# A change to a kernel

A Trainium2 kernel in raw Bass for eight cores. Each change is traced through the code before it is run; then its result is given, and at the end why.

## The inputs

From the reference program:

~~~python
kernel_name = 'mk_perceiver_d1_seqx_r4_0a1b65'
~~~

The reference program's inputs, by name, type and shape, before any split over the cores:

~~~text
x: float32 [8, 64, 256]
ctx_1024: float32 [8, 1601, 256]
L0_xattn_Wq: float32 [256, 256]
L0_xattn_Wk: float32 [256, 256]
L0_xattn_Wv: float32 [256, 256]
L0_xattn_gru_wih: float32 [768, 256]
L0_xattn_gru_whh: float32 [768, 256]
L0_xattn_gru_bih: float32 [768]
L0_xattn_gru_bhh: float32 [768]
L0_xattn_slot_norm_w: float32 [256]
L0_xattn_input_norm_w: float32 [256]
L0_attn_Wq: float32 [256, 1024]
L0_attn_Wkv: float32 [256, 2048]
L0_attn_Wout: float32 [1024, 256]
L0_attn_b_out: float32 [256]
L0_attn_pos_emb: float32 [64, 64]
L0_ffn_gate_w: float32 [256, 8]
L0_ffn_gate_up_w: float32 [8, 256, 1024]
L0_ffn_down_w: float32 [8, 512, 256]
~~~

## The kernel

This version passes the check below. Parts that the changes do not touch are left out, as marked.

~~~python
from contextlib import ExitStack
import numpy as np
import concourse.bass as bass
from concourse import mybir
ALU = mybir.AluOpType
ACT = mybir.ActivationFunctionType
AX_X = mybir.AxisListType.X
F32 = mybir.dt.float32
F16 = mybir.dt.float16
I16 = mybir.dt.int16
P = 128
WS = 64.0
MAGIC = 12582912.0
FAR = 1e9
HIGH = ((0, 0), (1, 0))
LOW = ((0, 1),)
PASSES = HIGH + LOW
ITERS = 3
BITS = (32, 16, 8, 4, 2)
ALL_BITS = sum(BITS)
def perceiver_program(nc, d, shapes):
    N, D, M, H, DH, E, F = shapes
    C = D // P
    MT = M // P + 1
    MR = MT - 1
    TAIL = M - MR * P
    EMPTY = (TAIL + 31) // 32 * 32
    G = 3 * D
    GC = G // P
# ... lines 30 to 36 stand in the diff
            return ctx.enter_context(nc.sbuf_tensor(name, shape, dt))
        def sem(name):
            return ctx.enter_context(nc.semaphore(name))
        bank = ctx.enter_context(nc.psum_tensor("bank", [P, 8, 512], F32))
# ... lines 41 to 59 left out
        GU, DN = 2 * F * C, F // P * D
        arena1 = sb("arena1", [P, 2 * (GU + DN)])
        X = arena1[:, 0:MT * C * (P + 1)].rearrange("p (t c n) -> p t c n", t=MT, c=C)
        sizes2 = dict(XT16=MT * P * C, wqk=4 * D, wv=C * D, wihT=C * G, whhT=C * G, A16=C * D, wih16=C * G,
                      whh16=C * G)
# ... lines 65 to 69 left out
        XT16 = at["XT16"].bitcast(F16).rearrange("p (a c m) -> p a c m", a=2, c=C)
# ... lines 71 to 77 left out
        A32 = sb("A32", [P, C, D])
        cols = sb("cols", [P, 2 * C + 2 * GC])
        iw_row = sb("iw_row", [P, D])
# ... lines 81 to 83 left out
        ms = sb("ms", [P, MT])
        ms_eps = sb("ms_eps", [P, MT])
        rinv = sb("rinv", [P, MT])
        h32 = sb("h32", [P, ITERS + 1, C * N])
        h_ws = sb("h_ws", [P, C * N])
        h16 = sb("h16", [P, ITERS + 1, 2, C, N], F16)
# ... lines 90 to 103 stand in the diff
        rz = sb("rz", [P, 2 * C, N])
        cand = sb("cand", [P, C * N])
        new = sb("new", [P, C * N])
        keep = sb("keep", [P, C * N])
        mix = sb("mix", [P, C * N])
        zh = sb("zh", [P, C * N])
        g1 = sb("g1", [P, C * N])
# ... lines 111 to 118 stand in the diff
        kT = sb("kT", [P, KC, N])
        pos_tab = sb("pos_tab", [P, N])
        restart = sb("restart", [P, KC, N])
        one_down = sb("one_down", [P, KC, N + 1])
        gu_early = sb("gu_early", [P, LATE, C, C, 2, FH])
        dn_early = sb("dn_early", [P, LATE, F // P, C, P])
        flat_of = [aqk32[:].rearrange("p w c n -> p (w c n)"), arena1[:], arena1[:, GU + DN:],
                   aqk16[:].bitcast(F32).rearrange("p w a c n -> p (w a c n)")]
# ... lines 127 to 134 left out
        def over(words, dt=F32):
            nonlocal base
            part = arena2[:, base:base + words]
            base += words
            return part if dt == F32 else part.bitcast(dt)
# ... lines 140 to 171 left out
        in_x, in_const, in_wqk, in_cols, in_iw, in_wv, in_wih, in_whh = (
            sem(n) for n in ("in_x", "in_const", "in_wqk", "in_cols", "in_iw", "in_wv", "in_wih", "in_whh"))
        in_X = [sem(f"in_X{k}") for k in range(3)]
        in_aqk, in_av, in_wo, in_pos, in_bo, in_gw = (
            sem(n) for n in ("in_aqk", "in_av", "in_wo", "in_pos", "in_bo", "in_gw"))
        in_ex = [sem(f"in_ex{e}") for e in range(E)]
# ... lines 178 to 186 stand in the diff
            sim_full gate_tanh gate_made pads_made tab_made moved picked up_done down_part cope_added
            logit_done p_exp p_done aT_full aT_done
            o_full y_full x3T_done logits_full e2_in e2_out
            up_full th_done sg_done hid_done hT_full hT_done down_done y_done mask_made step""".split()
# ... lines 191 to 200 stand in the diff
         logit_done, p_exp, p_done, aT_full,
         aT_done, o_full, y_full, x3T_done, logits_full, e2_in, e2_out,
# ... lines 203 to 216 stand in the diff
        QP, KP = ([bank[:, 2 * w + g, 0:HN] for g in range(2)] for w in range(2))
        SIM = [bank[:, 4 + g, 0:HN].rearrange("p (t n) -> p t n", n=N) for g in range(2)]
        EP = [bank[:, 6 + g, 0:HN].rearrange("p (t n) -> p t n", n=N) for g in range(2)]
        VP = bank[:, 0, :]
        AT = [bank[:, 2 + g, 0:2 * P] for g in range(2)]
        O = [[bank[:, b, 0:HN // 2] for b in pair] for pair in ((0, 1), (5, 6))]
        Y = bank[:, 4, 0:P]
        UPS = 3
# ... lines 225 to 234 stand in the diff
               for g, (t0, t1) in enumerate(pairs)]
        block = ctx.enter_context(nc.Block())
# ... lines 237 to 242 stand in the diff
            sp.wait_ge(tail_clear, 1)
            sp.dma_start(X[0:TAIL, MR, :, 0:P], d["ctx_tail"]).then_inc(in_X[2], 16)
            sp.dma_start(at["wv"], d["wv"]).then_inc(in_wv, 16)
            sp.dma_start(at["wihT"], d["wihT"]).then_inc(in_wih, 16)
            sp.dma_start(at["whhT"], d["whhT"]).then_inc(in_whh, 16)
            sp.dma_start(aqk32[:], d["aqk"]).then_inc(in_aqk, 16)
            sp.dma_start(av[:], d["av"]).then_inc(in_av, 16)
            sp.dma_start(pos_tab[:], d["pos"]).then_inc(in_pos, 16)
            for h in range(C):
                sp.dma_start(bo[h * N:(h + 1) * N, :], d["bo"][h].broadcast_to([N, P])).then_inc(in_bo, 16)
            sp.dma_start(gw[:], d["gw"]).then_inc(in_gw, 16)
            sp.dma_start(wo[:], d["wo"]).then_inc(in_wo, 16)
            for e in range(E):
                if e == LATE:
                    sp.wait_ge(aw_lo, 2 * C)
                elif e == LATE + 1:
                    sp.wait_ge(h_ready, ITERS + 1)
                elif e == LATE + 3:
                    sp.wait_ge(k_proj, 2)
                sp.dma_start(gu_of(e), d["gu"][e]).then_inc(in_ex[e], 16)
                sp.dma_start(dn_of(e), d["dn"][e]).then_inc(in_ex[e], 16)
            sp.wait_ge(y_done, 1)
            sp.dma_start(d["out"], y_out[:]).then_inc(stored, 16)
            sp.wait_ge(stored, 16)
        @block.gpsimd
        def _(pool):
# ... lines 269 to 276 stand in the diff
            pool.memset(restart[:], -FAR).then_inc(pool_made, 1)
            pool.wait_ge(pool_made, 4)
            pool.memset(one_down[:, :, 0:1], -FAR).then_inc(pool_made, 1)
# ... lines 280 to 284 left out
            def low_weights(k):
                w, c = divmod(k, C)
                pool.wait_ge(aw_hi, k + 1)
# ... lines 288 to 314 stand in the diff
                        low_weights(k)
            ln_scale(1)
            ln_scale(2)
        @block.scalar
# ... lines 319 to 325 stand in the diff
                act.activation(XT16[:, 0, :, t0 * P:t1 * P], XTP[g], ACT.Copy).then_inc(XT_hi, 1)
            def square_rows(t0, t1):
                for t in range(t0, t1):
                    ins = act.activation(junk[:, t].rearrange("p (c n) -> p c n", c=C), X[:, t, :, 0:P], ACT.Square,
                                         accum_out=ms[:, t:t + 1])
                ins.then_inc(ssq_act, 1)
            for c in range(C):
                act.wait_ge(A_scaled, c + 1)
                act.activation(A16[:, 0, c], A32[:, c], ACT.Copy).then_inc(A_hi, 1)
            def high_hh(c):
                act.wait_ge(in_whh, 16)
                act.activation(whh16[:, 0, c], whhT[:, c], ACT.Copy, scale=WS).then_inc(hh_hi, 1)
            def high_ih(c):
                act.wait_ge(ih_full, c + 1)
                act.wait_ge(iw_scaled, 2)
                act.activation(wih16[:, 0, c, 0:512], FOLD[c][0], ACT.Copy, scale=iw_ws[:, c:c + 1])
                act.activation(wih16[:, 0, c, 512:G], FOLD[c][1], ACT.Copy,
                               scale=iw_ws[:, c:c + 1]).then_inc(ih_hi, 1)
# ... lines 344 to 355 stand in the diff
                act.activation(aqk32[:, w, c], aqk32[:, w, c], ACT.Copy, scale=WS).then_inc(aw_scaled, 1)
                act.wait_ge(aw_scaled, k + 1)
                act.activation(aqk16[:, w, 0, c], aqk32[:, w, c], ACT.Copy).then_inc(aw_hi, 1)
# ... lines 359 to 384 stand in the diff
                    act.wait_ge(shifted, 2 * s + k + 1)
                    act.activation(e32[:, t0:t1], e32[:, t0:t1], ACT.Exp,
                                   scale=float(D) ** -0.5).then_inc(exp_done, 1)
                    if s == 0 and k == 0:
# ... lines 389 to 395 stand in the diff
                    for c in range(1, C):
                        high_ih(c)
                    for c in range(C):
# ... lines 399 to 401 left out
                act.wait_ge(uT_full, s + 1)
                act.activation(u16[:, 0], T, ACT.Copy).then_inc(u_hi, 1)
                act.wait_ge(r_full, s + 1)
                act.activation(rz[:, 0:C], R.rearrange("p (c n) -> p c n", n=N), ACT.Tanh,
                               scale=0.5 / WS).then_inc(r_tanh, 1)
                act.wait_ge(z_full, s + 1)
                act.activation(rz[:, C:2 * C], Z.rearrange("p (c n) -> p c n", n=N), ACT.Tanh,
                               scale=0.5 / WS).then_inc(z_tanh, 1)
                act.wait_ge(n_sum, s + 1)
                act.activation(new[:], cand[:], ACT.Tanh, scale=1.0 / WS).then_inc(n_tanh, 1)
            act.wait_ge(ln_turned, 2)
            act.activation(xT16[:, 0], T, ACT.Copy).then_inc(x_split_hi, 1)
            for g in range(2):
                act.wait_ge(q_proj, g + 1)
                act.activation(qT[:, hv[g]], QP[g].rearrange("p (t n) -> p t n", n=N), ACT.Copy,
                               scale=1.0 / WS).then_inc(q_taken, 1)
            def half_gates(g):
                act.wait_ge(sim_full, g + 1)
                act.activation(gate[:, hv[g]], SIM[g], ACT.Tanh, scale=0.5).then_inc(gate_tanh, 1)
            def both_tables(g):
                act.activation(tab[:, 0, hv[g], 0:N], EP[g], ACT.Copy)
                act.activation(tab[:, 1, hv[g], 0:N], EP[g], ACT.Copy).then_inc(tab_made, 1)
# ... lines 424 to 427 left out
            act.activation(gate[:, hv[1]], gate[:, hv[1]], ACT.Copy, bias=-0.5, scale=0.5).then_inc(gate_made, 1)
            both_tables(1)
            def move(g, i):
                cur, first = i % 2, BITS[i]
                act.wait_ge(picked, 2 * i + g + 1)
                act.activation(tab[:, 1 - cur, hv[g], first:], tab[:, cur, hv[g], first:], ACT.Copy).then_inc(moved, 1)
# ... lines 434 to 436 left out
            act.activation(v32, VP, ACT.Copy).then_inc(v_taken, 1)
# ... lines 438 to 441 left out
            for t in range(HT4):
                ins = act.activation(lg[:, t], SIM[0][:, t], ACT.Exp, bias=hmax[:, t:t + 1], accum_out=hsum[:, t:t + 1])
            ins.then_inc(p_exp, 1)
            act.wait_ge(logit_done, 2)
            act.activation(lg[:, HT4:], lg[:, HT4:], ACT.Exp).then_inc(p_exp, 1)
            def take_turned(g):
                act.wait_ge(aT_full, g + 1)
                act.activation(aT[:, 2 * g:2 * g + 2], AT[g].rearrange("p (u n) -> p u n", u=2), ACT.Copy).then_inc(aT_done, 1)
            def take_heads(g):
                act.wait_ge(o_full, g + 1)
                act.activation(oT[:, 0, 2 * g:2 * g + 2], O[g][0].rearrange("p (u n) -> p u n", n=N),
                               ACT.Copy).then_inc(heads_done[g], 1)
# ... lines 454 to 458 left out
            act.activation(x3T, T, ACT.Copy).then_inc(x3T_done, 1)
            def take_hidden(e):
                act.wait_ge(hT_full, e + 1)
                act.activation(hidT[:, e % 2].rearrange("p c n -> p (c n)"), HT[e % 2], ACT.Copy).then_inc(hT_done, 1)
            for e in range(E):
# ... lines 464 to 466 left out
                act.activation(th[:, e % 2], UP[e % UPS][:, 0:FH], ACT.Tanh, scale=0.5).then_inc(th_done, 1)
                if e == 0:
                    act.wait_ge(e2_in, 1)
                    act.activation(top[:, 3:4], top[:, 2:3], ACT.Exp).then_inc(e2_out, 1)
# ... lines 471 to 475 left out
        def _(pe):
            def split(out, stat, mov, first, last, passes=PASSES):
                todo = [(c, a, b) for a, b in passes for c in range(C)]
                for i, (c, a, b) in enumerate(todo):
                    ins = pe.matmul(out, stat(a, c), mov(b, c), start=(first and i == 0),
                                    stop=(last and i == len(todo) - 1))
                return ins
            def idle(b, n):
                for _ in range(n):
                    pe.matmul(bank[:, b, :], idle16[:, 0:P], idle16[:], start=True, stop=True)
# ... lines 486 to 488 left out
            def ln_turn(n):
                pe.wait_ge(ln_done, n + 1)
                pe.transpose(T, xn[:], ident).then_inc(ln_turned, 1)
            pe.wait_ge(idle_made, 1)
            idle(2, 9)
# ... lines 494 to 496 left out
            for c in range(C):
                for o in range(C):
                    last = pe.matmul(bank[:, c, 0:D], wqk[:, 0, o, c * P:(c + 1) * P], wqk[:, 1, o],
                                     start=(o == 0), stop=(o == C - 1))
                last.then_inc(A_full, 1)
            ln_turn(0)
# ... lines 503 to 509 stand in the diff
                                         start=(o == 0), stop=(o == C - 1))
                last.then_inc(ih_full, 1)
            def query(s, passes, ready):
                pe.wait_ge(ready, s + 1)
                if s == 0:
                    pe.wait_ge(A_lo, C)
                for e in range(C):
                    last = split(Q[:, e * N:(e + 1) * N], lambda a, c: A16[:, a, c, e * P:(e + 1) * P],
                                 lambda b, c: h16[:, s, b, c], passes is HIGH and e == 0,
                                 passes is LOW and e == C - 1, passes)
                if passes is LOW:
# ... lines 521 to 527 stand in the diff
                    for t in range(t0, t1):
                        last = pe.transpose(XTP[g][:, c, (t - t0) * P:(t - t0 + 1) * P], X[:, t, c, 0:P], ident)
                last.then_inc(XT_full, 1)
            def state_squares(s):
                pe.wait_ge(hsq_done, s + 1)
                for c in range(C):
                    last = pe.matmul(HMS, hsq[:, c * N:(c + 1) * N], ones[:, 0:1], start=(c == 0), stop=(c == C - 1))
                last.then_inc(ms_full, 1)
            def spread_scale(s):
# ... lines 537 to 553 stand in the diff
                out, to, b0, wide = GATES[gate]
                if s == 0:
                    pe.wait_ge(ident16_done, 1)
                    pe.wait_ge(b_lo, 1)
                    pe.wait_ge(in_whh, 16)
                    pe.wait_ge(h_ws_done, 1)
                else:
                    pe.wait_ge(hh_lo, C)
                for part in range(2):
                    pe.matmul(out.rearrange("p (c n) -> p c n", n=N), ident16[:],
                              bias16[:, part, b0:b0 + wide].unsqueeze(2).broadcast_to([P, wide, N]),
                              start=(part == 0), stop=False)
                for g in range(C):
# ... lines 567 to 571 left out
                    else:
                        split(to[:, g * N:(g + 1) * N], lambda a, c: whh16[:, a, c, col:col + P],
                              lambda b, c: h16[:, s, b, c], False, False)
            def gates_of_update(s):
                def share(out, g0, passes, last):
                    for g in range(C):
                        col = (g0 + g) * P
                        ins = split(out[:, g * N:(g + 1) * N], lambda a, c: wih16[:, a, c, col:col + P],
                                    lambda b, c: u16[:, b, c * N:(c + 1) * N], False, last and g == C - 1, passes)
                    return ins
                pe.wait_ge(u_hi, s + 1)
                share(R, 0, HIGH, False)
                pe.wait_ge(u_lo, s + 1)
                share(R, 0, LOW, True).then_inc(r_full, 1)
                share(NX, 2 * C, PASSES, True).then_inc(n_full, 1)
                if s == 0:
                    gate_of_state(s, 1)
                share(Z, C, PASSES, True).then_inc(z_full, 1)
            def update(s):
# ... lines 591 to 629 stand in the diff
                    gate_of_state(s, 0)
                else:
                    idle(0, 4)
                pe.wait_ge(upd_done, s + 1)
                pe.transpose(T, upd[:], ident).then_inc(uT_full, 1)
# ... lines 635 to 637 left out
                else:
                    idle(0, 2)
                gates_of_update(s)
                idle(0, 6)
            pe.wait_ge(h_ready, ITERS + 1)
            pe.transpose(T, h32[:, ITERS], ident).then_inc(h_turned, 1)
            idle(0, 4)
            ln_means(1)
            idle(0, 7)
            ln_turn(1)
            idle(0, 3)
            pe.wait_ge(x_split_hi, 1)
            pe.wait_ge(x_split_lo, 1)
            pe.wait_ge(aw_lo, 2 * C)
            def project(w, out, g, done):
                for i, t in enumerate(range(g * HT4, (g + 1) * HT4)):
                    last = split(out[g][:, i * N:(i + 1) * N], lambda a, c: aqk16[:, w, a, c, t * P:(t + 1) * P],
# ... lines 655 to 681 left out
            idle(3, 22)
            pe.wait_ge(picked, 7)
            idle(3, 6)
            def into_scores(g, part, last=False):
# ... lines 686 to 710 left out
            def attend_heads(g):
                pe.wait_ge(aT_done, g + 1)
                for u in range(2):
                    for h in range(2):
                        for r in range(2):
                            rows, out = slice(r * N, (r + 1) * N), slice(h * DH, (h + 1) * DH)
                            first = ((2 * g + u) * 2 + h) * DH
# ... lines 718 to 766 left out
            for c in range(C):
                for h in range(C):
                    last = pe.matmul(bank[h * N:(h + 1) * N, 6, 128:128 + E], x3T[:, c * N:(c + 1) * N], gw[:, c],
# ... lines 770 to 781 left out
        def _(dve):
            steps = [0]
            def link(ins):
                steps[0] += 1
                ins.then_inc(step, 1)
# ... lines 787 to 790 left out
            def ln_apply(n, src):
                dve.wait_ge(ln_sums, n + 1)
                dve.tensor_tensor(ln_md[:, n, 0:1], ln_mv[:, n, 0:1], LN[:, 0:1], ALU.subtract)
# ... lines 794 to 798 left out
                dve.tensor_scalar(xn[:], src, ln_md[:, n, 1:2], ln_r[:, n:n + 1], ALU.subtract,
# ... lines 800 to 805 left out
            dve.wait_ge(in_iw, 16)
            dve.tensor_scalar(iw_row[:], iw_row[:], WS, None, ALU.mult).then_inc(iw_scaled, 1)
            dve.wait_ge(in_cols, 16)
            dve.tensor_scalar(iw_ws[:], cols[:, C:2 * C], WS, None, ALU.mult).then_inc(iw_scaled, 1)
            dve.wait_ge(iw_scaled, 2)
            for c in range(C):
                dve.wait_ge(A_full, c + 1)
                dve.scalar_tensor_tensor(A32[:, c], bank[:, c, 0:D], cols[:, c:c + 1], iw_row[:], ALU.mult,
                                         ALU.mult).then_inc(A_scaled, 1)
            dve.wait_ge(ln_turned, 1)
            dve.tensor_copy(h32[:, 0], T).then_inc(h_ready, 1)
            dve.tensor_scalar(h_ws[:], T, WS, None, ALU.mult).then_inc(h_ws_done, 1)
            dve.tensor_copy(h16[:, 0, 0].rearrange("p c n -> p (c n)"), T).then_inc(h16_hi, 1)
            dve.wait_ge(h_ready, 1)
            dve.wait_ge(h16_hi, 1)
            dve.tensor_tensor(h16[:, 0, 1].rearrange("p c n -> p (c n)"), h32[:, 0],
                              h16[:, 0, 0].rearrange("p c n -> p (c n)"), ALU.subtract).then_inc(h16_lo, 1)
# ... lines 823 to 910 stand in the diff
                dve.tensor_scalar(upd[:], U[:, 0:P], rden[:], None, ALU.mult).then_inc(upd_done, 1)
                dve.wait_ge(u_hi, s + 1)
                dve.tensor_tensor(u16[:, 1], T, u16[:, 0], ALU.subtract).then_inc(u_lo, 1)
            def new_state(s):
# ... lines 915 to 924 left out
                dve.scalar_tensor_tensor(h32[:, s + 1], zh[:], 0.5, mix[:], ALU.mult, ALU.add).then_inc(h_ready, 1)
                if s + 1 < ITERS:
                    flat = "p c n -> p (c n)"
                    dve.scalar_tensor_tensor(h16[:, s + 1, 0].rearrange(flat), zh[:], 0.5, mix[:], ALU.mult,
                                             ALU.add).then_inc(h16_hi, 1)
                    dve.wait_ge(h_ready, s + 2)
                    dve.wait_ge(h16_hi, s + 2)
                    dve.tensor_tensor(h16[:, s + 1, 1].rearrange(flat), h32[:, s + 1],
                                      h16[:, s + 1, 0].rearrange(flat), ALU.subtract).then_inc(h16_lo, 1)
            def biases():
# ... lines 935 to 938 left out
                link(dve.tensor_scalar(bias16[:, 0], bias32[:], WS, None, ALU.mult))
                dve.scalar_tensor_tensor(bias16[:, 1], bias32[:], WS, bias16[:, 0], ALU.mult, ALU.subtract).then_inc(b_lo, 1)
            def low_state_weights(c):
                dve.wait_ge(hh_hi, c + 1)
                dve.scalar_tensor_tensor(whh16[:, 1, c], whhT[:, c], WS, whh16[:, 0, c], ALU.mult,
                                         ALU.subtract).then_inc(hh_lo, 1)
            def low_context(g):
                t0, t1 = pairs[g]
                dve.wait_ge(XT_hi, g + 1)
# ... lines 948 to 979 stand in the diff
                        dve.wait_ge(ih_hi, c + 1)
                        dve.scalar_tensor_tensor(wih16[:, 1, c, 0:512], FOLD[c][0], iw_ws[:, c:c + 1],
                                                 wih16[:, 0, c, 0:512], ALU.mult, ALU.subtract)
                        dve.scalar_tensor_tensor(wih16[:, 1, c, 512:G], FOLD[c][1], iw_ws[:, c:c + 1],
                                                 wih16[:, 0, c, 512:G], ALU.mult, ALU.subtract).then_inc(ih_lo, 1)
                take_update(s)
                if s == 0:
                    low_state_weights(0)
                new_state(s)
            dve.wait_ge(h_turned, 1)
            link(dve.tensor_tensor(x1[:], x_in[:], T, ALU.add))
# ... lines 991 to 995 left out
            dve.tensor_tensor(xT16[:, 1], T, xT16[:, 0], ALU.subtract).then_inc(x_split_lo, 1)
            dve.tensor_copy(xT32, T).then_inc(xT32_done, 1)
            for g in range(2):
                dve.wait_ge(k_proj, g + 1)
                dve.tensor_scalar(kT[:, hv[g]], KP[g].rearrange("p (t n) -> p t n", n=N), DH ** -0.5 / WS, None,
# ... lines 1001 to 1103 left out
            dve.tensor_tensor(lg[:, hv[1]], SIM[1], spread_heads(hmax, 1), ALU.subtract).then_inc(logit_done, 1)
# ... lines 1105 to 1127 left out
            dve.tensor_tensor(top[:, 2:3], top[:, 1:2], top[:, 0:1], ALU.subtract).then_inc(e2_in, 1)
# ... lines 1129 to 1149 left out
def kernel(x, ctx_1024, L0_xattn_Wq, L0_xattn_Wk, L0_xattn_Wv, L0_xattn_gru_wih, L0_xattn_gru_whh, L0_xattn_gru_bih,
# ... lines 1151 to 1154 left out
    B, N, D = x.shape
    M = ctx_1024.shape[1]
    DH = L0_attn_pos_emb.shape[0]
    HD = L0_attn_Wq.shape[1]
    H = HD // DH
    E, F = L0_ffn_gate_up_w.shape[0], L0_ffn_down_w.shape[1]
    C, MR, KC, FH = D // P, M // P, HD // P, F // (D // P)
# ... lines 1162 to 1211 left out
~~~

## The check

Each version is built for the chip and then run in the instruction-level simulator with its race detector on. The run must end, and the outputs must be finite and agree with the reference within bounds. A version can fail by a data race, a semaphore race, a deadlock, NaN or inf, wrong values, a read of memory that it has not written, or a refusal by the build. The simulator fills memory that was never written with NaN and refuses most reads of bytes that still belong to an earlier tile.

## Change 1, to the kernel above

~~~diff
--- before.py
+++ after.py
@@ -30,7 +30,6 @@
     KC = H * DH // P
     TA = 512 // N
     FH = F // C
-    ST = 2
     LATE = 4
     with ExitStack() as ctx:
         def sb(name, shape, dt=F32):
@@ -90,14 +89,13 @@
         hsq = sb("hsq", [P, C * N])
         hms = sb("hms", [P, 1])
         hr = sb("hr", [P, 1])
-        rb = sb("rb", [P, N])
+        q_raw = sb("q_raw", [P, C * N])
+        q32 = sb("q32", [P, C * N])
         q16 = sb("q16", [P, 2, C * N], F16)
-        rr = sb("rr", [P, MT, N])
         e32 = sb("e32", [P, MT, N])
         mx = sb("mx", [P, MT])
         shift = sb("shift", [P, MT])
         sm = sb("sm", [P, MT])
-        rw = sb("rw", [P, MT])
         rden = sb("rden", [P, 1])
         upd = sb("upd", [P, P])
         u16 = sb("u16", [P, 2, C * N], F16)
@@ -111,8 +109,6 @@
         aqk32 = sb("aqk32", [P, 2, C, H * DH])
         aqk16 = sb("aqk16", [P, 2, 2, C, H * DH], F16)
         junk = aqk16[:].rearrange("p w a c n -> p (w a c n)")[:, 0:MT * D].rearrange("p (t n) -> p t n", t=MT)
-        sq = aqk16[:].bitcast(F32).rearrange("p w a c n -> p (w a c n)")[:, MT * D // 2:][:, 0:ST * D].rearrange(
-            "p (t c n) -> p t c n", t=ST, c=C)
         av = sb("av", [P, C, 2, H * DH // 2])
         wo = sb("wo", [P, KC, C, P])
         bo = sb("bo", [P, P])
@@ -178,9 +174,9 @@
         stored = sem("stored")
         names = """pool_made tail_clear ident16_done ln_agg ln_sums ln_var_done ln_r_done ln_done ln_turned
             A_full A_scaled A_hi A_lo ih_full ih_hi ih_lo hh_hi hh_lo b_lo iw_scaled
-            idle_made XT_full XT_hi XT_lo ssq_act sq_done ssq_dve ssq_eps rinv_ready rms_done aw_scaled aw_hi aw_lo
-            h_ready h16_hi h16_lo hsq_done ms_full ms_read hr_ready rb_full rb_ready
-            q_full q_hi q_lo sc_full rr_done rr_late sc_read peaked shifted shift_done exp_done summed inverted weighed
+            idle_made xn_dve xn_pool XT_full XT_hi XT_lo ssq_act ssq_eps rinv_ready aw_scaled aw_hi aw_lo
+            h_ready h16_hi h16_lo hsq_done ms_full ms_read hr_ready rb_full
+            q_full q_out q_done q_hi q_lo sc_full peaked shifted shift_done exp_done summed inverted
             a_done h_ws_done U_full upd_done uT_full u_hi u_lo
             r_full n_full z_full r_tanh z_tanh n_sum n_tanh
             h_turned x1b_done x_split_hi x_split_lo xT32_done q_proj k_proj v_proj q_taken k_taken v_taken
@@ -191,10 +187,10 @@
         S = {n: sem(n) for n in names}
         (pool_made, tail_clear, ident16_done, ln_agg, ln_sums, ln_var_done, ln_r_done, ln_done, ln_turned,
          A_full, A_scaled, A_hi, A_lo, ih_full, ih_hi, ih_lo, hh_hi, hh_lo, b_lo, iw_scaled,
-         idle_made, XT_full, XT_hi, XT_lo, ssq_act, sq_done, ssq_dve, ssq_eps, rinv_ready, rms_done, aw_scaled, aw_hi, aw_lo,
-         h_ready, h16_hi, h16_lo, hsq_done, ms_full, ms_read, hr_ready, rb_full, rb_ready,
-         q_full, q_hi, q_lo, sc_full, rr_done, rr_late, sc_read, peaked, shifted, shift_done, exp_done, summed, inverted,
-         weighed, a_done, h_ws_done, U_full, upd_done, uT_full, u_hi, u_lo,
+         idle_made, xn_dve, xn_pool, XT_full, XT_hi, XT_lo, ssq_act, ssq_eps, rinv_ready, aw_scaled, aw_hi, aw_lo,
+         h_ready, h16_hi, h16_lo, hsq_done, ms_full, ms_read, hr_ready, rb_full,
+         q_full, q_out, q_done, q_hi, q_lo, sc_full, peaked, shifted, shift_done, exp_done, summed, inverted,
+         a_done, h_ws_done, U_full, upd_done, uT_full, u_hi, u_lo,
          r_full, n_full, z_full, r_tanh, z_tanh, n_sum, n_tanh,
          h_turned, x1b_done, x_split_hi, x_split_lo, xT32_done, q_proj, k_proj, v_proj, q_taken, k_taken,
          v_taken, sim_full, gate_tanh, gate_made, pads_made, tab_made, moved, picked, up_done, down_part, cope_added,
@@ -203,14 +199,13 @@
          up_full, th_done, sg_done, hid_done, hT_full, hT_done, down_done, y_done, mask_made, step) = (S[n] for n in names)
         heads_done = [sem(f"heads_done{g}") for g in range(2)]
         half_step = [sem(f"half_step{g}") for g in range(2)]
-        SC = bank[:, 0:2, :].rearrange("p b n -> p (b n)")[:, 0:MT * N].rearrange("p (t n) -> p t n", n=N)
         U = bank[:, 2, 0:P + 1]
         R, Z = bank[:, 3, 0:C * N], bank[:, 5, 0:C * N]
         NX, NH = bank[:, 4, 0:C * N], bank[:, 4, C * N:2 * C * N]
-        T, Q = bank[:, 6, 0:P], bank[:, 6, P:P + C * N]
-        FOLD = ((bank[:, 6, :], bank[:, 7, 512 - (G - 512):]), (bank[:, 4, :], bank[:, 5, 0:G - 512]))
+        T, Q = bank[:, 6, 0:P], bank[:, 2, 256:256 + C * N]
+        FOLD = ((bank[:, 6, :], bank[:, 0, 512 - (G - 512):]), (bank[:, 4, :], bank[:, 5, 0:G - 512]))
         LN = bank[:, 7, 0:2]
-        HMS, RB = bank[0:N, 7, 8:9], bank[:, 7, 64:64 + N]
+        HMS, RB = bank[0:N, 6, 256:257], bank[:, 6, 320:320 + N]
         HT4 = KC // 2
         HN = HT4 * N
         hv = [slice(g * HT4, (g + 1) * HT4) for g in range(2)]
@@ -225,10 +220,8 @@
         UP = [bank[:, k, :] for k in range(UPS)]
         HT = [bank[:, 3 + k, 0:C * P] for k in range(2)]
         OUT = bank[:, 5, 0:P]
-        SPREAD_AT = 4
-        halves = ((0, TA), (TA, MT))
         parts = ((0, TA // 2), (TA // 2, TA), (TA, MT))
-        EARLY = 3
+        SC = [bank[:, b, 0:(t1 - t0) * N].rearrange("p (t n) -> p t n", n=N) for b, (t0, t1) in zip((0, 1, 7), parts)]
         pairs = [(t0, min(t0 + 2, MT)) for t0 in range(0, MT, 2)]
         loads = ((0, TA // 2), (TA // 2, TA), (TA, MR))
         XTP = [bank[:, 3 + g % 3, 0:C * (t1 - t0) * P].rearrange("p (c n) -> p c n", c=C)
@@ -237,6 +230,7 @@
         @block.sync
         def _(sp):
             sp.dma_start(x_in[:], d["x"]).then_inc(in_x, 16)
+            sp.dma_start(iw_row[:], d["iw_row"].broadcast_to([P, D])).then_inc(in_iw, 16)
             sp.dma_start(const[:], d["const"]).then_inc(in_const, 16)
             for k, (t0, t1) in enumerate(loads):
                 sp.dma_start(X[:, t0:t1, :, 0:P], d["ctx_main"][:, t0:t1]).then_inc(in_X[k], 16)
@@ -269,8 +263,11 @@
             pool.memset(idle16[:], 0.0).then_inc(idle_made, 1)
             pool.memset(X[:, MR], 0.0).then_inc(tail_clear, 1)
             pool.wait_ge(tail_clear, 1)
-            pool.memset(X[EMPTY:EMPTY + 1, MR, :, P:P + 1], 1e-6 * N * 1e-6 ** 0.5).then_inc(tail_clear, 1)
+            pool.memset(X[EMPTY:EMPTY + 1, MR, :, P:P + 1], 1e-6 * N).then_inc(tail_clear, 1)
             pool.wait_ge(tail_clear, 2)
+            pool.memset(X[0:TAIL, MR, :, P:P + 1], 1.0).then_inc(tail_clear, 1)
+            pool.wait_ge(tail_clear, 3)
+            pool.memset(X[:, 0:MR, :, P:P + 1], 1.0).then_inc(tail_clear, 1)
             pool.memset(minus_half[:], -0.5).then_inc(pool_made, 1)
             pool.memset(ones[:], 1.0).then_inc(pool_made, 1)
             pool.memset(one_down[:], -1.0).then_inc(pool_made, 1)
@@ -288,27 +285,26 @@
                 pool.tensor_tensor(aqk16[:, w, 1, c], aqk32[:, w, c], aqk16[:, w, 0, c],
                                    ALU.subtract).then_inc(aw_lo, 1)
             def row_norms(k):
-                t0, t1 = halves[k]
+                t0, t1 = parts[k]
                 pool.wait_ge(ssq_eps, k + 1)
                 pool.tensor_tensor(rinv[:, t0:t1], ms_eps[:, t0:t1], minus_half[:, t0:t1], ALU.pow).then_inc(rinv_ready, 1)
             ln_scale(0)
             for c in range(C):
                 pool.wait_ge(A_hi, c + 1)
                 pool.tensor_tensor(A16[:, 1, c], A32[:, c], A16[:, 0, c], ALU.subtract).then_inc(A_lo, 1)
-            pool.wait_ge(in_X[2], 32)
-            for t in range(MT - ST, MT):
-                pool.tensor_tensor(sq[:, t - MT + ST], X[:, t, :, 0:P], X[:, t, :, 0:P], ALU.mult).then_inc(sq_done, 1)
+            def normal_pair(k):
+                t0 = parts[k][0] + 2
+                pool.wait_ge(rinv_ready, k + 1)
+                pool.tensor_tensor(X[:, t0:t0 + 2, :, 0:P], X[:, t0:t0 + 2, :, 0:P],
+                                   rinv[:, t0:t0 + 2].unsqueeze(2).unsqueeze(3).broadcast_to([P, 2, C, P]),
+                                   ALU.mult).then_inc(xn_pool, 1)
             for s in range(ITERS):
                 pool.wait_ge(ms_read, s + 1)
                 pool.tensor_tensor(hr[0:N], hms[0:N], minus_half[0:N, 0:1], ALU.pow).then_inc(hr_ready, 1)
                 if s == 0:
-                    row_norms(0)
-                    row_norms(1)
-                t0, t1 = parts[2]
-                pool.wait_ge(rinv_ready, 2)
-                pool.wait_ge(rb_ready, s + 1)
-                pool.tensor_tensor(rr[:, t0:t1], rinv[:, t0:t1].unsqueeze(2).broadcast_to([P, t1 - t0, N]),
-                                   rb[:].unsqueeze(1).broadcast_to([P, t1 - t0, N]), ALU.mult).then_inc(rr_late, 1)
+                    for k in range(3):
+                        row_norms(k)
+                        normal_pair(k)
                 if s:
                     pool.wait_ge(a_done, 3 * s + 3)
                     for k in range((s - 1) * C, s * C):
@@ -319,7 +315,6 @@
         def _(act):
             act.dma_start(cols[:], d["cols"]).then_inc(in_cols, 16)
             act.dma_start(at["wqk"], d["wqk"]).then_inc(in_wqk, 16)
-            act.dma_start(iw_row[:], d["iw_row"].broadcast_to([P, D])).then_inc(in_iw, 16)
             def high_context(g):
                 t0, t1 = pairs[g]
                 act.wait_ge(XT_full, g + 1)
@@ -344,12 +339,9 @@
             def square_state(s):
                 act.wait_ge(h_ready, s + 1)
                 act.activation(hsq[:], h32[:, s], ACT.Square, scale=float(D) ** -0.5).then_inc(hsq_done, 1)
-            def high_query(s):
+            def take_query(s):
                 act.wait_ge(q_full, s + 1)
-                act.activation(q16[:, 0], Q, ACT.Copy, scale=1.0 / WS).then_inc(q_hi, 1)
-            def take_rb(s):
-                act.wait_ge(rb_full, s + 1)
-                act.activation(rb[:], RB, ACT.Copy).then_inc(rb_ready, 1)
+                act.activation(q_raw[:], Q, ACT.Copy, scale=1.0 / WS).then_inc(q_out, 1)
             def scale_weights(k):
                 w, c = divmod(k, C)
                 act.wait_ge(in_aqk, 16)
@@ -359,26 +351,19 @@
             for s in range(ITERS):
                 square_state(s)
                 if s == 0:
-                    act.wait_ge(in_X[0], 16)
+                    for k in range(2):
+                        act.wait_ge(in_X[k], 16)
+                        square_rows(*parts[k])
+                        if k == 0:
+                            take_query(s)
                     high_context(0)
-                    square_rows(0, 2)
                     high_context(1)
-                    square_rows(2, TA // 2)
-                    high_context(2)
-                high_query(s)
-                if s == 0:
-                    act.wait_ge(in_X[1], 16)
-                    square_rows(TA // 2, TA // 2 + 2)
-                    high_context(EARLY)
-                    square_rows(TA // 2 + 2, TA)
-                take_rb(s)
-                if s == 0:
                     act.wait_ge(in_X[2], 32)
-                    for g in range(EARLY + 1, len(pairs)):
+                    square_rows(*parts[2])
+                    for g in range(2, len(pairs)):
                         high_context(g)
-                        t = TA + g - EARLY - 1
-                        square_rows(t, t + 1)
                 else:
+                    take_query(s)
                     scale_weights((s - 1) * C)
                 for k in range(2):
                     t0, t1 = parts[k]
@@ -389,7 +374,7 @@
                         high_ih(0)
                 act.wait_ge(shift_done, s + 1)
                 for t in range(*parts[2]):
-                    ins = act.activation(e32[:, t], e32[:, t], ACT.Exp, scale=float(D) ** -0.5,
+                    ins = act.activation(e32[:, t], SC[2][:, t - TA], ACT.Exp, scale=float(D) ** -0.5,
                                          bias=shift[:, t:t + 1], accum_out=sm[:, t:t + 1])
                 ins.then_inc(exp_done, 1)
                 if s == 0:
@@ -503,7 +488,7 @@
             def fold_values(e):
                 pe.wait_ge(in_wv, 16)
                 pe.wait_ge(in_wih, 16)
-                pe.wait_ge(rb_ready, 1)
+                pe.wait_ge(shifted, 1)
                 for out, g0, g1 in ((FOLD[e][0], 0, 512), (FOLD[e][1], 512, G)):
                     for o in range(C):
                         last = pe.matmul(out, wv[:, o, e * P:(e + 1) * P], wihT[:, o, g0:g1],
@@ -521,7 +506,7 @@
                     last.then_inc(q_full, 1)
             def turn_context(g):
                 t0, t1 = pairs[g]
-                pe.wait_ge(in_X[min(t0 // (TA // 2), 2)], 16 if t0 < TA else 32)
+                pe.wait_ge((xn_dve, xn_pool)[g % 2 if g < 6 else 0], (1, 1, 2, 2, 3, 3, 4)[g])
                 if g > 2:
                     pe.wait_ge(XT_lo, g - 2)
                 for c in range(C):
@@ -537,17 +522,15 @@
                 pe.wait_ge(hr_ready, s + 1)
                 pe.matmul(RB, hr[0:N].broadcast_to([N, P]), ident[0:N, 0:N], start=True, stop=True).then_inc(rb_full, 1)
             def scores(s, k):
-                t0, t1 = halves[k]
-                if s == 0:
-                    pe.wait_ge(XT_lo, (TA // 2, len(pairs))[k])
+                t0, t1 = parts[k]
+                if s == 0:
+                    pe.wait_ge(XT_lo, (2, 4, len(pairs))[k])
                 for passes, ready in ((HIGH, q_hi), (LOW, q_lo)):
                     pe.wait_ge(ready, s + 1)
                     for t in range(t0, t1):
-                        last = split(SC[:, t], lambda a, c: XT16[:, a, c, t * P:(t + 1) * P],
+                        last = split(SC[k][:, t - t0], lambda a, c: XT16[:, a, c, t * P:(t + 1) * P],
                                      lambda b, c: q16[:, b, c * N:(c + 1) * N], passes is HIGH and t == t0,
                                      passes is LOW and t == t1 - 1, passes)
-                        if s and k == 0 and passes is HIGH and t == SPREAD_AT:
-                            spread_scale(s)
                 last.then_inc(sc_full, 1)
             GATES = ((R, R, 0, C), (Z, Z, C, C), (bank[:, 4, 0:2 * C * N], NH, 2 * C, 2 * C))
             def gate_of_state(s, gate):
@@ -591,39 +574,39 @@
                 for k, (t0, t1) in enumerate(parts):
                     pe.wait_ge(a_done, 3 * s + k + 1)
                     if s == 0 and k == 0:
-                        pe.wait_ge(rms_done, 1)
-                        pe.wait_ge(tail_clear, 2)
+                        pe.wait_ge(tail_clear, 4)
                     for t in range(t0, t1):
                         for c in range(C):
                             last = pe.matmul(U[c * N:(c + 1) * N], e32[:, t], X[:, t, c], start=(t == 0),
                                              stop=(t == MT - 1))
                 last.then_inc(U_full, 1)
             for s in range(ITERS):
-                if s == 0:
-                    for g in range(EARLY):
-                        turn_context(g)
                 if s:
                     state_squares(s)
                 query(s, HIGH, h16_hi)
                 if s == 0:
                     state_squares(s)
                 query(s, LOW, h16_lo)
-                if s == 0:
-                    for g in range(EARLY, len(pairs) - 1):
+                if s:
+                    idle(0, 2)
+                spread_scale(s)
+                if s == 0:
+                    idle(1, 4)
+                    for g in range(4):
                         turn_context(g)
-                        idle(2, 1)
-                    spread_scale(s)
-                scores(s, 0)
-                if s == 0:
-                    turn_context(len(pairs) - 1)
+                    scores(s, 0)
+                    scores(s, 1)
+                    for g in range(4, len(pairs)):
+                        turn_context(g)
                     fold_values(0)
-                scores(s, 1)
-                if s == 0:
+                    scores(s, 2)
                     fold_values(1)
                 else:
+                    for k in range(3):
+                        scores(s, k)
                     for gate in range(3):
                         gate_of_state(s, gate)
-                    pe.wait_ge(sc_read, 3 * s + 3)
+                    pe.wait_ge(shifted, 2 * s + 1)
                     idle(0, 8)
                 update(s)
                 if s == 0:
@@ -823,88 +806,62 @@
             def state_scale_start(s):
                 dve.wait_ge(ms_full, s + 1)
                 dve.tensor_scalar(hms[0:N], HMS, 1e-6, None, ALU.add).then_inc(ms_read, 1)
-            def low_query(s):
+            def scale_query(s):
+                dve.wait_ge(q_out, s + 1)
+                dve.wait_ge(rb_full, s + 1)
+                dve.tensor_tensor(q32[:].rearrange("p (c n) -> p c n", c=C), q_raw[:].rearrange("p (c n) -> p c n", c=C),
+                                  RB.unsqueeze(1).broadcast_to([P, C, N]), ALU.mult).then_inc(q_done, 1)
+                dve.wait_ge(q_done, s + 1)
+                dve.tensor_copy(q16[:, 0], q32[:]).then_inc(q_hi, 1)
                 dve.wait_ge(q_hi, s + 1)
-                dve.scalar_tensor_tensor(q16[:, 1], Q, 1.0 / WS, q16[:, 0], ALU.mult, ALU.subtract).then_inc(q_lo, 1)
+                dve.tensor_tensor(q16[:, 1], q32[:], q16[:, 0], ALU.subtract).then_inc(q_lo, 1)
             def bc(t):
                 return t.unsqueeze(2).broadcast_to([P, t.shape[1], N])
-            def row_rms():
-                for c in range(C):
-                    dve.tensor_tensor(X[:, 0:MR, c, P], ms_eps[:, 0:MR], rinv[:, 0:MR], ALU.mult)
-                    ins = dve.tensor_tensor(X[0:TAIL, MR, c, P:P + 1], ms_eps[0:TAIL, MR:MT], rinv[0:TAIL, MR:MT],
-                                            ALU.mult)
-                ins.then_inc(rms_done, 1)
-            def both_norms(s):
-                dve.wait_ge(rb_ready, s + 1)
-                if s == 0:
-                    dve.wait_ge(rinv_ready, 1)
-                dve.tensor_tensor(rr[:, 0:TA], bc(rinv[:, 0:TA]), rb[:].unsqueeze(1).broadcast_to([P, TA, N]),
-                                  ALU.mult).then_inc(rr_done, 1)
+            def normal_rows(tiles):
+                for t in tiles:
+                    ins = dve.tensor_scalar(X[:, t, :, 0:P], X[:, t, :, 0:P], rinv[:, t:t + 1], None, ALU.mult)
+                ins.then_inc(xn_dve, 1)
+            def peak(s, n):
+                t0, t1 = parts[n]
+                dve.wait_ge(sc_full, 3 * s + n + 1)
+                dve.reduce_max(mx[:, t0:t1], SC[n], AX_X).then_inc(peaked, 1)
+            def shift_down(s, n):
+                t0, t1 = parts[n]
+                dve.wait_ge(peaked, 3 * s + n + 1)
+                dve.tensor_tensor(e32[:, t0:t1], SC[n], bc(mx[:, t0:t1]), ALU.subtract).then_inc(shifted, 1)
             def softmax(s):
-                first, middle, last = parts
-                def read(part):
-                    t0, t1 = part
-                    dve.tensor_tensor(e32[:, t0:t1], SC[:, t0:t1], rr[:, t0:t1], ALU.mult).then_inc(sc_read, 1)
-                def peak(n, part):
-                    t0, t1 = part
-                    dve.wait_ge(sc_read, 3 * s + n + 1)
-                    dve.reduce_max(mx[:, t0:t1], e32[:, t0:t1], AX_X).then_inc(peaked, 1)
-                def shift_down(n, part):
-                    t0, t1 = part
-                    dve.wait_ge(peaked, 3 * s + n + 1)
-                    dve.tensor_tensor(e32[:, t0:t1], e32[:, t0:t1], bc(mx[:, t0:t1]), ALU.subtract).then_inc(shifted, 1)
-                def total(n, part):
-                    t0, t1 = part
+                def total(n):
+                    t0, t1 = parts[n]
                     dve.wait_ge(exp_done, 3 * s + n + 1)
                     dve.reduce_sum(sm[:, t0:t1], e32[:, t0:t1], AX_X).then_inc(summed, 1)
-                def invert(n, part):
-                    t0, t1 = part
+                def invert(n):
+                    t0, t1 = parts[n]
                     if n < 2:
                         dve.wait_ge(summed, 2 * s + n + 1)
+                    else:
+                        dve.wait_ge(exp_done, 3 * s + 3)
                     dve.reciprocal(sm[:, t0:t1], sm[:, t0:t1]).then_inc(inverted, 1)
-                def weigh(n, part):
-                    t0, t1 = part
+                def attend(n):
+                    t0, t1 = parts[n]
                     dve.wait_ge(inverted, 3 * s + n + 1)
-                    dve.tensor_tensor(rw[:, t0:t1], sm[:, t0:t1], rinv[:, t0:t1], ALU.mult).then_inc(weighed, 1)
-                def attend(n, part):
-                    t0, t1 = part
-                    dve.wait_ge(weighed, 3 * s + n + 1)
-                    dve.tensor_tensor(e32[:, t0:t1], e32[:, t0:t1], bc(rw[:, t0:t1]), ALU.mult).then_inc(a_done, 1)
+                    dve.tensor_tensor(e32[:, t0:t1], e32[:, t0:t1], bc(sm[:, t0:t1]), ALU.mult).then_inc(a_done, 1)
                 if s:
-                    both_norms(s)
-                dve.wait_ge(rr_done, s + 1)
-                dve.wait_ge(sc_full, 2 * s + 1)
-                read(first)
-                read(middle)
-                peak(0, first)
-                peak(1, middle)
-                shift_down(0, first)
-                if s == 0:
-                    dve.wait_ge(ssq_eps, 2)
-                    dve.wait_ge(rinv_ready, 2)
-                    row_rms()
+                    peak(s, 0)
+                    shift_down(s, 0)
+                else:
                     biases()
-                dve.wait_ge(sc_full, 2 * s + 2)
-                dve.wait_ge(rr_late, s + 1)
-                read(last)
-                total(0, first)
-                shift_down(1, middle)
-                invert(0, first)
-                peak(2, last)
-                weigh(0, first)
-                u0, u1 = last
+                peak(s, 1)
+                shift_down(s, 1)
+                peak(s, 2)
+                u0, u1 = parts[2]
                 dve.wait_ge(peaked, 3 * s + 3)
                 dve.tensor_scalar(shift[:, u0:u1], mx[:, u0:u1], -float(D) ** -0.5, None,
                                   ALU.mult).then_inc(shift_done, 1)
-                attend(0, first)
-                total(1, middle)
-                invert(1, middle)
-                weigh(1, middle)
-                attend(1, middle)
-                dve.wait_ge(exp_done, 3 * s + 3)
-                invert(2, last)
-                weigh(2, last)
-                attend(2, last)
+                for n in range(3):
+                    if n < 2:
+                        total(n)
+                    invert(n)
+                    attend(n)
             def take_update(s):
                 dve.wait_ge(U_full, s + 1)
                 link(dve.reciprocal(rden[:], U[:, P:P + 1]))
@@ -948,32 +905,36 @@
                 dve.tensor_tensor(XT16[:, 1, :, t0 * P:t1 * P], XTP[g], XT16[:, 0, :, t0 * P:t1 * P],
                                   ALU.subtract).then_inc(XT_lo, 1)
             def row_scale(k):
-                t0, t1 = halves[k]
-                dve.wait_ge(ssq_act, (4, 7)[k])
-                if k == 1:
-                    dve.wait_ge(ssq_dve, 1)
+                t0, t1 = parts[k]
+                dve.wait_ge(ssq_act, k + 1)
                 dve.tensor_scalar(ms_eps[:, t0:t1], ms[:, t0:t1], 1.0 / D, 1e-6, ALU.mult, ALU.add).then_inc(ssq_eps, 1)
             for s in range(ITERS):
-                if s == 0:
+                state_scale_start(s)
+                if s == 0:
+                    row_scale(0)
+                    dve.wait_ge(rinv_ready, 1)
+                    normal_rows((0, 1))
+                    scale_query(s)
+                    row_scale(1)
                     low_context(0)
-                state_scale_start(s)
-                if s == 0:
-                    for g in range(1, EARLY):
+                    dve.wait_ge(rinv_ready, 2)
+                    normal_rows((4, 5))
+                    low_context(1)
+                    row_scale(2)
+                    low_context(2)
+                    dve.wait_ge(rinv_ready, 3)
+                    normal_rows((8, 9))
+                    normal_rows((12,))
+                    low_context(3)
+                    peak(s, 0)
+                    shift_down(s, 0)
+                    for g in range(4, len(pairs)):
                         low_context(g)
-                low_query(s)
-                if s == 0:
-                    low_context(EARLY)
-                    dve.wait_ge(sq_done, ST)
-                    dve.reduce_sum(ms[:, MT - ST:MT], sq[:, 0:ST].rearrange("p t c n -> p t (c n)"),
-                                   AX_X).then_inc(ssq_dve, 1)
-                    row_scale(0)
-                    for g in range(EARLY + 1, len(pairs)):
-                        low_context(g)
-                    row_scale(1)
-                    both_norms(s)
-                elif s == 1:
-                    for c in range(1, C):
-                        low_state_weights(c)
+                else:
+                    if s == 1:
+                        for c in range(1, C):
+                            low_state_weights(c)
+                    scale_query(s)
                 softmax(s)
                 if s == 0:
                     for c in range(C):
~~~

### Trace

1. The hunks in order, with no judgement.
 - `ST`, `rb`, `rr`, `rw`, `sq` go; `q_raw`, `q32` come.
 - Semaphores `sq_done, ssq_dve, rms_done, rb_ready, rr_done, rr_late, sc_read, weighed` go; `xn_dve, xn_pool, q_out, q_done` come.
 - PSUM: `Q` goes to bank 2, `FOLD[0][1]` to bank 0, `HMS` and `RB` to bank 6, `SC` to banks 0, 1, 7.
 - SP takes the `iw_row` load.
 - Pool: four `tail_clear` memsets, `row_norms` by `parts`, `normal_pair`.
 - ACT: `take_query`, reordered squares, last exp from `SC[2]`.
 - PE: new waits in `turn_context`, `fold_values`, `scores`, new order and idles.
 - DVE: `scale_query`, `normal_rows`, new softmax and loop order.

2. Sizes. `FOLD` has two entries indexed by c, so C=2, D=256, G=768. `T` is P wide and is copied to `h32[:, 0]` of C*N, so N=64 and TA=8. The seven-entry wait tuple and `normal_rows((12,))` give MT=13, MR=12. Parts are (0,4),(4,8),(8,13), and there are seven pairs. SC widths are 256, 256, 320 fp32, each inside one bank. `Q` is bank 2 columns 256:384, beside `U` at 0:129. `FOLD[0][1]` is bank 0 columns 256:512. SBUF shrinks: `rr` alone was 832 words and the additions are 256.

3. Names. The string and the tuple list the same new names, in the same order in the printed hunks. No printed line still uses `halves`, `EARLY`, `rb_ready` or `sc_read`.

4. Do the tiles all get normalised once, and does each transpose wait for the right one? DVE takes 0,1 (`xn_dve` 1), 4,5 (2), 8,9 (3), 12 (4). Pool's `t0 = parts[k][0] + 2` takes 2,3; 6,7; 10,11 (`xn_pool` 1,2,3). `turn_context(0)` waits xn_dve 1, g=1 xn_pool 1, g=2 xn_dve 2, g=3 xn_pool 2, g=4 xn_dve 3, g=5 xn_pool 3, g=6 xn_dve 4. All match, and all 13 tiles are covered.

5. Could a square read a row already scaled? `square_rows(*parts[k])` increments `ssq_act` to k+1, `row_scale(k)` waits for that, Pool waits `ssq_eps` k+1, and both writers wait `rinv_ready` k+1. The raw read is complete first. The load is covered too: ACT waits `in_X[2]` at 32, main plus tail. Pool's operands are [P,2,C,P] in SBUF with zero-step `rinv`, and it touches no PSUM.

6. The extra column. `tail_clear` goes 1, 2, 3, 4, each later memset behind a wait for the previous one. SP needs 1 before the tail DMA, whose bytes 0:P are disjoint from column P. PE waits 4 before the first `U` matmul. Real rows hold 1.0, so the denominator is the attention sum. The empty row has zero scores, attention 1/N, column 1e-6*N, contribution 1e-6. Formerly it was 1e-6*N*1e-3 with rinv=1e3, the same. Its data are 0 times 1e3, still finite.

7. Arithmetic of the scores. `RB` repeats hr along partitions, so `q32` is q times 1/rms(h), and X carries 1/rms(x). The product equals the old SC*rr. The value side used rinv in `rw`; it is now in X, and `attend` uses `sm` only. `take_query` divides by WS. The fp16 high and low parts are rebuilt from `q32`, each behind its wait (`q_done`, `q_hi`).

8. Deadlock at s=0? PE: query HIGH, squares, query LOW, `spread_scale` on `hr_ready` 1. Pool gives that after `ms_read` 1, which DVE gives first. ACT: squares part 0, then `take_query` on `q_full` 1. DVE: row_scale(0), rinv_ready 1, rows 0,1, then scale_query. ACT squares part 1, so row_scale(1) proceeds. low_context(0) needs XT_hi 1, from turn(0), whose xn_dve 1 exists. DVE reaches rinv_ready 2, because it issued row_scale(1) earlier, and then xn_dve 2. low_context(1) needs xn_pool 1. ACT squares part 2 after high_context(1), so row_scale(2) proceeds. low_context(2) needs turn(2), satisfied by xn_dve 2. Rows 8,9,12 follow, then low_context(3).

9. Continuing: scores(0,0) needs XT_lo 2 and scores(0,1) needs XT_lo 4, both given before `peak(s, 0)`. Turns 4, 5, 6 need XT_lo 2, 3, 4, available. `fold_values(0)` needs shifted 1, which DVE gives before low_context(4). scores(0,2) needs XT_lo 7; DVE reaches it without waiting on fold. ACT's `high_ih(0)` between exps needs only ih_full 1 from PE and earlier iw_scaled. No cycle.

10. Bank 0. Does fold overwrite or collide with SC[0]? Peak and shift on it finish by shifted 1. Do idles overwrite FOLD[0][1] before ACT and DVE read it? At s=0 the new idle is `idle(1, 4)` on bank 1, whose A data were consumed before A_lo C. The printed idle(0,4), idle(0,2) and idle(0,8) are in else branches. idle(0,6) follows the update, after DVE's FOLD reads, which precede upd_done. For s=1, `shifted, 2 * s + 1` is 3: part 0 of s=1 has been read, and bank 0 holds no other score. Closed.

11. Bank 6. HMS at s=0 is written after h16_hi, the last DVE read of T. In later iterations it follows the u_lo wait inside gates_of_update. RB is written after ms_read via hr_ready, and its DVE read precedes q_lo, scores and shifted 1, hence fold. Q has left this bank, so the squares' start between HIGH and LOW clears no Q bits; the Trainium skill's PSUM page confines that clearing to one bank and the quadrants written.

12. Bank 2. U's start clears Q's bits, but q_out precedes a_done. Query(s+1) waits h16_hi of the new state, after U was read. Between HIGH and LOW nothing writes bank 2, since the old `idle(2, 1)` calls are gone.

13. Bank 7. SC[2] is read by DVE `peak`, then ACT after shift_done, which comes after peaked 3s+3. DVE then reads only SBUF softmax data, so the two readers do not meet. The next PE write is after a_done. LN(0) was consumed before ln_done, and LN(1) comes after the last state.

14. Banks 3 to 5. A turn g>2 waits XT_lo g-2, exactly the previous user of its bank. fold_values(1) on banks 4 and 5 follows the XT_lo 7 wait. Same-bank ACT and DVE reads are serialised by XT_hi and ih_hi.

15. Softmax counts at s=1: peaked 4,5,6; shifted 3,4; exp_done 4,5,6; summed 3,4; inverted 4,5,6; a_done 4,5,6. Each wait uses the same formula. invert(2) waits exp_done for the accumulated `sm`. e32 rewrites follow sc_full, which PE issues after the previous U matmuls; the Trainium skill's TensorE page says matmuls complete in program order.

16. Reuse of `q_raw` and `q16`: ACT's next write of `q_raw` waits q_full of the next state, downstream of both reads, and DVE's next writes of `q16` follow it behind q_out. `iw_row` moved queue only; DVE still waits in_iw 16. Hidden lines could hold a stale name, but none is visible.

17. Weighing. No fault was found. The riskiest access is FOLD[0][1] in bank 0 beside SC[0], closed by `pe.wait_ge(shifted, 1)`. The in-place scaling of X is closed by the ssq_act, ssq_eps, rinv_ready chain. The forecast is a pass.

Verdict before the run: it passes the check (chance of passing: 88 in 100).

### Result

The version passed the check. It also gave the right result on a Trainium2 chip.

## Why change 1 passed

A near version failed with a data race:

~~~text
PsumBankConflict: PSUM bank conflict (core 0): PE WRITE(bank) and the earlier DVE READ(bank) both use PSUM bank 6, partitions 0-31, and nothing orders them: the earlier instruction is DVE instruction #15 and engine PE is only synchronized with DVE instructions through #13.
Prior Instruction I-1591 : DVE TensorCopy out=[dt.float16@h16_set:[[1024, 128], [1, 128]]] in=[dt.float32@bank_set+3072:[[4096, 128], [1, 128]]]  update:S[h16_hi]++1
[cut]
~~~

From that version to this one:

~~~diff
--- before.py
+++ after.py
@@ -582,6 +582,9 @@
                 last.then_inc(U_full, 1)
             for s in range(ITERS):
-                state_squares(s)
+                if s:
+                    state_squares(s)
                 query(s, HIGH, h16_hi)
+                if s == 0:
+                    state_squares(s)
                 query(s, LOW, h16_lo)
                 if s:
~~~

The change puts `HMS` into bank 6, where `T` holds the turned state. For s=0, DVE reads `T` three times: the `h32[:, 0]` copy (`h_ready`), `h_ws`, and the `h16[:, 0, 0]` copy (`h16_hi`). `state_squares(0)` waits only on `hsq_done`. ACT produces that after `h_ready`, so it orders PE behind the first of those reads alone.

The near version ran `state_squares(s)` before `query(s, HIGH, h16_hi)` for every s. Its message names DVE #15, the `h16` copy from bank 6, with PE synchronized only through #13. By program order #13 is the `h32` copy. This version first issues `query(s, HIGH, h16_hi)`, whose `pe.wait_ge(ready, s + 1)` puts PE behind the last of those reads. The rule is stated by the message and by the Trainium skill's PSUM page: accesses by two engines to one bank and quadrant must be ordered, even at different columns.

For s>0 the squares may come first. PE has already passed the u_lo wait in `gates_of_update`, and the new state is not read from `T`. The starting kernel already had the s=0 order, but its `HMS` lay in bank 7, away from `T`. `RB`, also in bank 6, follows DVE's `HMS` read through `ms_read` and `hr_ready`.

The trace in hindsight. The forecast was right. Step 11 decided it: "HMS at s=0 is written after h16_hi, the last DVE read of T", which is what the near version lacked.

Step 10 is false in "The printed idle(0,4), idle(0,2) and idle(0,8) are in else branches". The added `idle(0, 2)` before `spread_scale(s)` stands under `if s:`, and one `idle(0, 4)` follows the `h_turned` transpose outside the loop. Neither runs while FOLD[0][1] awaits its readers.

Step 12 is false in "since the old `idle(2, 1)` calls are gone". They stood after query LOW, so they never separated HIGH from LOW.

The passing run leaves no fault from the left-out lines, which steps 3 and 16 left open. The chip run also gave the right result.

To carry over. When a PSUM output moves into a bank that another engine still reads, check that the writer waits for the last of those reads and not just the one that feeds its data. Here that means `h16_hi`, where `hsq_done` covers only the `h32` copy.
